# A change to a kernel

A Trainium2 kernel in raw Bass. Each change is traced through the code before it is run; then its result is given, and at the end why.

## The inputs

From the reference program:

~~~python
kernel_name = 'mk_adaln_d2_jaxref_r8_339e1a'
~~~

The reference program's inputs, by name, type and shape:

~~~text
L0_attn_x: float32 [2, 1024, 128]
L0_attn_W_in: float32 [512, 128]
L0_attn_conv_w: float32 [256, 4]
L0_attn_conv_b: float32 [256]
L0_attn_W_x: float32 [96, 256]
L0_attn_W_dt: float32 [256, 64]
L0_attn_b_dt: float32 [256]
L0_attn_A_log: float32 [256, 16]
L0_attn_D_param: float32 [256]
L0_attn_W_out: float32 [128, 256]
L0_ffn_router_w: float32 [8, 128]
L0_ffn_w1: float32 [8, 512, 128]
L0_ffn_b1: float32 [8, 512]
L0_ffn_w2: float32 [8, 128, 512]
L0_ffn_b2: float32 [8, 128]
L0_c: float32 [2, 128]
L0_wmod: float32 [128, 768]
L1_attn_rms_weight: float32 [128]
L1_attn_w_A: float32 [128, 128]
L1_attn_b_A: float32 [128]
L1_attn_w_x: float32 [128, 128]
L1_attn_w_sidegate: float32 [128, 128]
L1_attn_w_output: float32 [128, 128]
L1_attn_w_o: float32 [128, 128]
L1_ffn_router_w: float32 [16, 128]
L1_ffn_router_bias: float32 [16]
L1_ffn_bank_mag: float32 [16, 128, 256]
L1_ffn_bank_freq: float32 [16, 128, 256]
L1_ffn_bank_phase: float32 [16, 256]
L1_ffn_bank_down: float32 [16, 256, 128]
L1_ffn_norm_w: float32 [128]
L1_c: float32 [2, 128]
L1_wmod: float32 [128, 768]
~~~

## The kernel

This version passes the check below. Parts that the changes do not touch are left out, as marked.

~~~python
from contextlib import ExitStack
import concourse.bass as bass
from concourse import mybir
F32 = mybir.dt.float32
BF16 = mybir.dt.bfloat16
I32 = mybir.dt.int32
ALU = mybir.AluOpType
ACT = mybir.ActivationFunctionType
AX = mybir.AxisListType.X
P = 128
BATCH = 2
T = 2048
NTILE = T // P
CHUNK = 512
NCHUNK = T // CHUNK
CT = CHUNK // P
SEQ = T // BATCH
C = 128
DIN = 256
ND = DIN // P
NS = 16
TAPS = 4
PAD = TAPS - 1
R = 64
E0, F0 = 8, 512
E1, H1 = 16, 256
FK0, FK1 = F0 // P, H1 // P
ST0 = (2 * T + E0 * (P - 1)) // P
ST1 = (2 * T + E1 * (P - 1)) // P
XR = 8
AHEAD0 = 13
PACK = (8, 6)
WR = 3
PICKS = 2 * NTILE
XS = T + P
COUNT = 2 * T
ROWS_AHEAD = 5
GT = 4
NG = (ST1 + GT - 1) // GT
NPAIR = (ST1 + 1) // 2
# ... lines 41 to 47 stand in the diff
BIG = 64.0
LOWEST = -3.0e38
MAGIC = 1.5 * 2.0 ** 23
MAGIC_P = P * MAGIC
TURN = 6.283185
PI = 3.141592653589793
SA, CA, GA, SB, CB, GB = range(6)
TP, C_BANK, Y_BANK = 0, 0, 6
DECAY = (1, 2, 5)
FRONT, BACK = 3, 4
XT1, PA, PX, PS, PG, BK1, XT2, SQ1 = range(8)
MOD_AT = E0 * (F0 // P)
PHASE_AT = MOD_AT + 4 * BATCH
SCORE = (SQ1, XT1)
RANK1 = (PA, PX)
TABLE = (PS, XT2)
W0, W1 = 3, 4
STEPS = NCHUNK * NS
PAIRS = STEPS // 2
RING = 4
TAB = 96
# ... lines 69 to 71 left out
    at, out = 0, {}
# ... lines 73 to 78 left out
K, NCONST = columns([("ident", P), ("tri", P), ("sel", NS), ("eiota", E1), ("jiota", ST1),
                     ("reset", E1 * NTILE)])
def adaln_two_layers(nc, x, consts, vecs, w_in, conv_rows, w_x, w_dt, w_out, w1, b1, w2, b2, wmod,
                     w4, wo, mf, phase, down, norm_w, rbias1, out):
    h_dram = nc.dram_tensor("h_dram", (T + 1, C), F32, kind="Internal").ap()
    x_slots = nc.dram_tensor("x_slots", (E1 * XS, C), F32, kind="Internal").ap()
    y_dram = [nc.dram_tensor(f"y_dram{l}", (2 * T + n * P, C), F32, kind="Internal").ap()
              for l, n in enumerate((ST0, ST1))]
# ... lines 87 to 90 left out
    with ctx:
        start_at = 16512
        top = [start_at]
        def place(name, shape, dt=F32, at=None):
            size = 2 if dt == BF16 else 4
            for s in shape[1:]:
                size *= s
            begin = top[0] if at is None else at
            end = begin + (size + 31) // 32 * 32
            if at is None:
                top[0] = end
            assert end <= 229344, (name, end)
            return nc.alloc_sbuf_tensor_at(name, shape, dt, offset=begin), end
        def put(name, shape, dt=F32):
            return place(name, shape, dt)[0]
        def sem(name):
            return ctx.enter_context(nc.semaphore(name))
# ... lines 108 to 111 left out
        hT = put("hT", [P, BATCH, PAD + SEQ])
# ... lines 113 to 122 left out
        phaseT, _ = place("phaseT", [P, E1, FK1], at=ln_at)
# ... lines 124 to 133 left out
        rows_i = put("rows_i", [P, 2, ST1], I32)
# ... lines 135 to 138 left out
        spare = put("spare", [P, ST1])
        NPACK = [(n + w - 1) // w for n, w in zip((ST0, ST1), PACK)]
        tile_f = put("tile_f", [P, max(n * w for n, w in zip(NPACK, PACK))])
        pack_w = put("pack_w", [P, 2, max(PACK)])
        pack_f = put("pack_f", [P, max(NPACK)])
        pack_i = put("pack_i", [P, 2, max(NPACK)], I32)
# ... lines 145 to 149 left out
        modT = put("modT", [P, BATCH, 4])
# ... lines 151 to 156 left out
        b1T, _ = place("b1T", [P, E0, FK0], at=neg_at)
# ... lines 158 to 161 left out
        xcmp = put("xcmp", [P, (ST1 + 1) * E1])
        f0_at = top[0]
        w1r, _ = place("w1r", [P, WR, F0], at=f0_at)
# ... lines 165 to 172 left out
        sq1, e = place("sq1", [P, CHUNK], at=e)
        xnT, e = place("xnT", [P, NCHUNK, CHUNK], at=e)
        assert e <= m_at
        freq, e = place("freq", [P, ST1, H1], at=f0_at)
# ... lines 177 to 191 left out
        wmod_s, _ = place("wmod_s", [P, 2, 6 * C], at=e)
# ... lines 193 to 202 left out
        wout_s, _ = place("wout_s", [P, ND, C], at=e1)
        prod, e = place("prod", [P, RING, ND, CHUNK], at=e)
        carry, e = place("carry", [P, ND, NS], at=e)
        yT, _ = place("yT", [P, ND, CHUNK], at=route_at + E1 * NTILE * 4)
# ... lines 207 to 214 left out
        mf_s, e = place("mf_s", [P, E1, 2 * H1], at=m_at)
# ... lines 216 to 221 left out
        y0 = [None, None]
        y0[0], e = place("y0a", [P, NTILE, C], at=e)
        y0[1], e = place("y0b", [P, NTILE, C], at=e)
        p_hot, e = place("p_hot", [P, 2, P, NTILE], BF16, at=y0_at)
        j_rows, e = place("j_rows", [P, 2, 2 * ST1, NTILE], BF16, at=e)
        j_hot, e = place("j_hot", [P, 2, ST1, NTILE], BF16, at=e)
        p_rep, e = place("p_rep", [P, P, NTILE], BF16, at=e)
        j_rep, e = place("j_rep", [P, ST1, NTILE], BF16, at=e)
        slot_f, e = place("slot_f", [P, 2, NTILE], at=e)
        slot_m, e = place("slot_m", [P, 2, NTILE], at=e)
        tile_of, e = place("tile_of", [P, 2, NTILE], BF16, at=e)
        row_of, e = place("row_of", [P, 2, NTILE], BF16, at=e)
        hi_b, e = place("hi_b", [P, PICKS], BF16, at=e)
        p_iota, e = place("p_iota", [P, P], at=e)
        picked, e = place("picked", [P, ST1], at=e)
        rows_f, e = place("rows_f", [P, 2, ST1], at=e)
        w4_s, e = place("w4_s", [P, 4, C], at=e)
        wo_s, e = place("wo_s", [P, C], at=e)
# ... lines 240 to 256 stand in the diff
        hold = route[:, 0:2 * GT, :].rearrange("p (q a) h -> p q a h", q=2)
        ps = ctx.enter_context(nc.psum_tensor("ps", [P, 8, CHUNK], F32))
        def bank(b, n=1):
            return ps[:, b, :] if n == 1 else ps[:, b:b + n, :]
        def chunk_of(buf, c):
            at = PAD + c % 2 * CHUNK
            return buf[:, c // 2, at:at + CHUNK]
        def decay_of(g, d):
            return bank(DECAY[(2 * g + d) % 3])
        def summed(g):
            c, n = divmod(g, NS)
            return c * NS + (1 if n == 0 else n + 1 if n >= NS - 3 else n if n % 2 == 0 else n + 2)
        def conv_bank(c, d):
            return FRONT if c else (FRONT, 5)[d]
        def dbl_bank(c):
            return FRONT if c else 7
        def dt_bank(d):
            return (FRONT, BACK)[d]
        def out_bank(c):
            return BACK if c + 1 < NCHUNK else FRONT
        def z_bank(c, d):
            return FRONT if c else (FRONT, BACK)[d]
        ident = cst[:, K["ident"]]
        conv_b, b_dt, d_skip = vec[:, V["convb"]], vec[:, V["bdt"]], vec[:, V["dskip"]]
        names = ("in_small in_x in_wmod in_ssm in_w1 in_b1 in_l1 in_nw in_down zeros_set h_saved mod_silu mod_ps mod_done "
 "consts_b ln_stats ln_rstd h_ready hT_ps hT_sb conv_ps z_ps xc_ready zs_ready dbl_ps dtlow_sb "
 "dt_ps dt_taken softp_done dt_ready bcf_ready b_rows_saved z_raw xc_raw c_ps a_ready bu_ready scan_done prod_ready prod_pool "
# ... lines 284 to 290 stand in the diff
        loaded = [sem(f"rows_loaded{u}") for u in range(XR)]
        gathered = [sem(f"gathered{c}") for c in range(NCHUNK)]
        b_loaded = [sem(f"b_loaded{u}") for u in range(BRING)]
# ... lines 294 to 302 stand in the diff
            return lambda j: packs[j // w] // n ** (j % w) % n
        def pair(p):
            return range(2 * p, min(2 * p + 2, ST1))
        def slots_loaded(p):
            u, n = p % SLOT_RINGS, p // SLOT_RINGS
            ring, w = (b_loaded, u) if u < BRING else (c_loaded, u - BRING)
            return ring[w], 16 * len(range(w, PAIRS, BRING)) + 32 * n
        def group(g):
            return slice(GT * g, min(GT * (g + 1), ST1))
        def group_slots(g):
            at = GT * g % (2 * QG * GT)
            return slice(at, at + group(g).stop - group(g).start)
        block = ctx.enter_context(nc.Block())
        @block.sync
        def _(sp):
            sp.dma_start(vec[:, :], vecs).then_inc(S["in_small"], 16)
            sp.dma_start(cst[:, :], consts).then_inc(S["in_small"], 16)
            for c in range(NCHUNK):
                sp.dma_start(x_tok[:, c * CT:(c + 1) * CT, :], x_rows[:, c * CT:(c + 1) * CT, :]).then_inc(S["in_x"], 16)
# ... lines 322 to 362 left out
            expert = experts(sp, 0)
            for j in range(ST0):
                e = expert(j)
                if j >= WR:
                    sp.wait_ge(S["up_ps0"], j - WR + 1)
                sp.dma_start(w1r[:, j % WR, :], w1[:, bass.ds(e, 1), :].rearrange("p a f -> p (a f)")).then_inc(w1_loaded[j % WR], 16)
                if WR <= j < WR + 2 * E1:
                    es = slice((j - WR) // 2, (j - WR) // 2 + 1)
                    if (j - WR) % 2 == 0:
                        sp.dma_start(mf_s[:, es, :], mf[:, es, :]).then_inc(S["in_f1"], 16)
                    else:
                        sp.dma_start(down_s[:, es, :, :], down[:, es, :, :]).then_inc(S["in_down"], 16)
            def load_rows(l, n, c, y):
                if c == 0:
                    for u in range(XR):
                        sp.wait_ge(saved[u], 16 * (rounds(l, u) + len(range(u, n, XR))))
                for k in range(2):
                    at = k * T + c * CHUNK
                    rows = y_dram[l][at:at + CHUNK, :].rearrange("(t p) c -> p t c", p=P)
                    sp.dma_start(y[k][:, c * CT:(c + 1) * CT, :], rows).then_inc(gathered[c], 16)
            for c in range(NCHUNK):
# ... lines 384 to 403 stand in the diff
            sp.wait_ge(S["spread"], 16 * PICKS)
            sp.wait_ge(S["padded"], 16 * E1)
            for p in range(ROWS_AHEAD):
                load_slots(p)
            for p in range(MR, NPAIR + MR):
                if p < NPAIR:
                    load_weights(p)
                if p - MR + ROWS_AHEAD < NPAIR:
                    load_slots(p - MR + ROWS_AHEAD)
            for c in range(NCHUNK):
                load_rows(1, ST1, c, y1)
            for c in range(NCHUNK):
                sp.wait_ge(S["o_final"], c + 1)
                sp.dma_start(out_rows[:, c * CT:(c + 1) * CT, :], x_tok[:, c * CT:(c + 1) * CT, :]).then_inc(S["stored"], 16)
            sp.wait_ge(S["stored"], 16 * NCHUNK)
        @block.gpsimd
        def _(pool):
            chain = [0]
# ... lines 422 to 425 left out
            def take_rows(j):
# ... lines 427 to 431 left out
                pool.indirect_dma_start(xl0[:, j % (2 * XR), :], None, h_dram,
                                        bass.IndirectOffsetOnAxis(ap=rows_i[:, 0, j:j + 1], axis=0)).then_inc(loaded[u], 16)
            def put_rows(l, j, ys, slots, copied):
# ... lines 435 to 438 left out
                pool.indirect_dma_start(y_dram[l], bass.IndirectOffsetOnAxis(ap=rows_i[:, 1, j:j + 1], axis=0),
# ... lines 440 to 443 left out
            for l, n in enumerate((E0, E1)):
                for i in range(PACK[l]):
# ... lines 446 to 454 left out
            pool.memset(hT[:, :, 0:PAD], 0.0).then_inc(S["pad_zeroed"], 1)
            pool.memset(ones_c[:, :], 1.0 / C).then_inc(S["pad_zeroed"], 1)
            def inputs(g):
                c, n = divmod(g, NS)
# ... lines 459 to 493 left out
            for j in range(ST0):
                put_rows(0, j, ys0, XR, j + 3)
                if j + AHEAD0 < ST0:
# ... lines 497 to 503 left out
            def weigh_first(c):
                ts = slice(c * CT, (c + 1) * CT)
                pool.wait_ge(gathered[c], 16 * 2)
                nc.gpsimd.tensor_tensor(y0[0][:, ts, :], y0[0][:, ts, :], wts[:, 0, ts].unsqueeze(2).broadcast_to([P, CT, C]),
                                        ALU.mult).then_inc(S["y_scaled"], 1)
            weigh_first(0)
            weigh_first(1)
            inverse_std(0, "ln1", "rs1")
            weigh_first(2)
            inverse_std(1, "ln1", "rs1")
            weigh_first(3)
            inverse_std(2, "ln1", "rs1")
            inverse_std(3, "ln1", "rs1")
            def spread_rows(c, k):
                pool.wait_ge(S["slots_ready"], c + 1)
                pool.wait_ge(S["rows1"], c + 1)
                for t in range(c * CT, (c + 1) * CT):
                    pool.indirect_dma_start(x_slots, bass.IndirectOffsetOnAxis(ap=slot_i[:, k, t:t + 1], axis=0),
                                            h_tok[:, t, :], None).then_inc(S["spread"], 16)
            inverse_std(0, "ln2", "rs2")
            inverse_std(1, "ln2", "rs2")
            inverse_std(2, "ln2", "rs2")
            spread_rows(0, 0)
            inverse_std(3, "ln2", "rs2")
# ... lines 528 to 532 left out
            for j in range(ST1):
                put_rows(1, j, ys1, 2 * XR, j // 2 + 1)
        @block.scalar
        def _(act):
# ... lines 537 to 542 left out
            def rstd(s, c):
                act.wait_ge(S["ln_stats"], s * NCHUNK + c + 1)
                if s == 0:
                    then(nc.scalar.activation(ln_rs[:, c, :], ln_m2[:, c, :], ACT.Ln, bias=vec_eps(LN_EPS), scale=1.0 / C))
                else:
                    then(nc.scalar.activation(ln_rs[:, c, :], ln_mv[:, c, :, 1], ACT.Ln, bias=vec_eps(LN_EPS)))
                nc.scalar.activation(ln_rs[:, c, :], ln_rs[:, c, :], ACT.Exp, scale=-0.5).then_inc(S["ln_rstd"], 1)
# ... lines 550 to 558 left out
            def columns_first(c):
                act.wait_ge(S["hT_ps"], c + 1)
                act.wait_ge(S["pad_zeroed"], 1)
                nc.scalar.activation(chunk_of(hT, c), bank(TP), ACT.Copy).then_inc(S["hT_sb"], 1)
            def z_copy(c, d):
# ... lines 564 to 566 left out
                nc.scalar.activation(zsT[:, c % 2, d, :], bank(z_bank(c, d)), ACT.Copy).then_inc(S["z_raw"], 1)
            def conv_copy(c, d):
                act.wait_ge(S["conv_ps"], 2 * c + d + 1)
                nc.scalar.activation(xcT[:, c % 2, d, :], bank(conv_bank(c, d)), ACT.Identity,
                                     bias=conv_b[:, d:d + 1]).then_inc(S["xc_raw"], 1)
# ... lines 572 to 587 left out
            def dt_parts(c, d):
# ... lines 589 to 594 left out
                nc.scalar.activation(dtT[:, c % 2, d, :], bank(b), ACT.Relu, bias=b_dt[:, d:d + 1])
                nc.scalar.activation(softp[:, d, :], bank(b), ACT.Abs, bias=b_dt[:, d:d + 1]).then_inc(S["dt_taken"], 1)
            def dt_logs(c, d):
                act.wait_ge(S["dt_taken"], 2 * c + d + 1)
                then(nc.scalar.activation(softp[:, d, :], softp[:, d, :], ACT.Exp, scale=-1.0))
                nc.scalar.activation(bank(dt_bank(d)), softp[:, d, :], ACT.Ln, bias=1.0).then_inc(S["softp_done"], 1)
            def decays(g):
                c, n = divmod(g, NS)
                if n == 0:
                    act.wait_ge(S["dt_ready"], 2 * c + 2)
                for d in range(ND):
                    if 2 * g + d >= 3:
                        act.wait_ge(S["scan_done"], 2 * g + d - 2)
                    nc.scalar.activation(decay_of(g, d), dtT[:, c % 2, d, :], ACT.Exp,
                                         scale=neg_a[:, d, n:n + 1]).then_inc(S["a_ready"], 1)
            def carry_out(g):
                c, n = divmod(g, NS)
                act.wait_ge(S["scan_done"], 2 * g + 2)
                nc.scalar.activation(carry[:, :, n:n + 1], hs[:, g % RING, :, CHUNK - 1:CHUNK], ACT.Copy).then_inc(S["carried"], 1)
            def normed_rows(c):
                act.wait_ge(S["rs1"], c + 1)
                for t in range(CT):
                    ins = nc.scalar.activation(h_tok[:, c * CT + t, :], x_tok[:, c * CT + t, :], ACT.Identity,
                                               bias=ln_nmr[:, c, t:t + 1], scale=ln_rs[:, c, t:t + 1])
                ins.then_inc(S["xhat1"], 1)
            def columns_out(c):
# ... lines 621 to 624 left out
                nc.scalar.activation(hR[:, :], bank(BACK), ACT.Identity, bias=modT0[:, b, 1:2], scale=modT0[:, b, 0:1]).then_inc(S["hT_sb"], 1)
# ... lines 626 to 640 left out
            act.wait_ge(S["modT_ps"], 1)
# ... lines 642 to 644 left out
            for g in range(STEPS):
                c, n = divmod(g, NS)
# ... lines 647 to 663 left out
            act.wait_ge(S["modT_ps"], 2)
            nc.scalar.activation(modT[:, :, :], ps[:, C_BANK, MOD_AT:MOD_AT + BATCH * 4].rearrange("p (b k) -> p b k", k=4), ACT.Copy)
            nc.scalar.activation(phaseT[:, :, :], ps[:, C_BANK, PHASE_AT:PHASE_AT + FK1 * E1].rearrange("p (e k) -> p e k", k=FK1), ACT.Identity,
                                 bias=eps_s[:, 2:3], scale=1.0 / (2 * PI)).then_inc(S["phase_ready"], 1)
# ... lines 668 to 672 left out
            for k in range(2):
                act.wait_ge(S["j_hot_ready"], k + 1)
                nc.scalar.activation(j_rows[:, k, ST0:2 * ST0, :], j_hot[:, k, 0:ST0, :], ACT.Copy,
                                     scale=p_next[:, 0:1]).then_inc(S["lo_ready"], 1)
# ... lines 677 to 679 left out
            def first_half(j):
                e = expert(j)
                act.wait_ge(S["up_ps0"], j + 1)
                for k in range(FK0 // 2):
                    ins = nc.scalar.activation(ht0[:, j % 2, k * P:(k + 1) * P], ps[:, 2 + j % 2, k * P:(k + 1) * P], ACT.Relu,
                                               bias=b1T[:, bass.ds(e, 1), k])
                ins.then_inc(S["first_sb0"], 1)
            act.wait_ge(S["tiles_ready"], 1)
            act.wait_ge(S["b1_ready"], 1)
            expert = experts(act, 0)
            copy_xt0(0)
            copy_xt0(1)
            for j in range(ST0):
                first_half(j)
                if j + 2 < ST0:
                    copy_xt0(j + 2)
            act.wait_ge(S["in_f1"], 16 * E1)
            nc.scalar.activation(mf_s[:, :, H1:2 * H1], mf_s[:, :, H1:2 * H1], ACT.Copy, scale=1.0 / (2 * PI)).then_inc(S["bank_scaled"], 1)
            act.preload_act_table_set(LOG_EXP)
            def normed(c, rs_done, counted, done):
                act.wait_ge(S[rs_done], counted + c + 1)
                for t in range(CT):
                    ins = nc.scalar.activation(h_tok[:, c * CT + t, :], x_tok[:, c * CT + t, :], ACT.Identity,
                                               bias=ln_nmr[:, c, t:t + 1], scale=ln_rs[:, c, t:t + 1])
                ins.then_inc(S[done], 1)
            def columns_in(c):
# ... lines 706 to 712 stand in the diff
            def rms_columns(c):
                act.wait_ge(S["ss_ps"], c + 1)
                then(nc.scalar.activation(xnT[:, c, :], bank(SQ1), ACT.Ln, bias=eps_s[:, 0:1]))
                nc.scalar.activation(xnT[:, c, :], xnT[:, c, :], ACT.Exp, scale=-0.5).then_inc(S["rms1"], 1)
            def columns_router(c):
                b = c // 2
                act.wait_ge(S["t2_ps"], c + 1)
                nc.scalar.activation(chunk_of(hT, c), bank(XT2), ACT.Identity, bias=modT[:, b, 3:4], scale=modT[:, b, 2:3]).then_inc(S["hT2"], 1)
            def sigmoids(c):
                cs = slice(c * CHUNK, (c + 1) * CHUNK)
                act.wait_ge(S["p4_ps"], 4 * c + 2)
                nc.scalar.activation(sideT[:, cs], bank(PS), ACT.Sigmoid).then_inc(S["p4_side"], 1)
                if c + 1 == NCHUNK:
                    columns_router(0)
                act.wait_ge(S["p4_ps"], 4 * c + 3)
                nc.scalar.activation(aT[:, cs], bank(PA), ACT.Sigmoid, bias=vec[:, V["ba"]]).then_inc(S["p4_a"], 1)
                act.wait_ge(S["p4_ps"], 4 * c + 4)
                nc.scalar.activation(gateT[:, cs], bank(PG), ACT.Sigmoid).then_inc(S["p4_gate"], 1)
            def rows_out(c):
                act.wait_ge(S["back_ps"], c + 1)
                nc.scalar.activation(h_tok[:, c * CT:(c + 1) * CT, :].rearrange("p t c -> p (t c)"), bank((PS, PG)[c % 2]),
                                     ACT.Copy).then_inc(S["rows1"], 1)
            def normed_in(c):
                normed(c, "rs1", NCHUNK, "xhat1")
            def normed_out(c):
                normed(c, "rs2", 0, "xhat2")
# ... lines 739 to 765 left out
            counts = [act.value_load(count_i[TAB:TAB + 1, g:g + 1], min_val=0, max_val=T * COUNT + T) for g in range(E1 // 2)]
            for e in range(E1):
                n = counts[e // 2] // COUNT if e % 2 else counts[e // 2] % COUNT
                act.dma_start(x_slots[bass.ds(n + e * XS, P), :], zero_s[:, :]).then_inc(S["padded"], 16)
            def copy_xt1(p):
                n = len(pair(p)) * P
                act.wait_ge(S["xt_ps1"], 2 * p + len(pair(p)) + 2)
                nc.scalar.activation(xt1[:, p % 2, 0:n], ps[:, p % 2, 0:n], ACT.Copy).then_inc(S["xt_sb1"], 1)
            def freq_abs(p):
                g, n = p // 2, len(pair(p))
# ... lines 776 to 781 left out
            def mag_copy(p):
                n, at = len(pair(p)), 2 * p % (2 * QG * GT)
# ... lines 784 to 788 left out
            def softplus_tail(g):
                f = fabs[:, g % 2, 0:group(g).stop - group(g).start, :]
                act.wait_ge(S["up_abs1"], 2 * g + 2)
                nc.scalar.activation(f, f, ACT.Exp, scale=-2 * PI).then_inc(S["soft_e1"], 1)
                act.wait_ge(S["soft_e1"], g + 1)
                nc.scalar.activation(f, f, ACT.Ln, bias=1.0).then_inc(S["soft_l1"], 1)
            def trig(g):
# ... lines 796 to 798 left out
                nc.scalar.activation(freq[:, group(g), :], freq[:, group(g), :], ACT.Sin, scale=-TURN).then_inc(S["trig1"], 1)
# ... lines 800 to 819 left out
            def squares(c):
                act.wait_ge(S["o_mix"], c + 1)
                for t in range(c * CT, (c + 1) * CT):
                    ins = nc.scalar.activation(o1sq[:, t, :], o1[:, t, :], ACT.Square, scale=C ** -0.5, accum_out=ssum[:, t:t + 1])
# ... lines 824 to 826 left out
                then(nc.scalar.activation(ss, ss, ACT.Ln, bias=vec_eps(RMS_EPS2)))
                nc.scalar.activation(ss, ss, ACT.Exp, scale=-0.5).then_inc(S["o_rstd"], 1)
            def weigh_second(c):
                act.wait_ge(gathered[c], 16 * 4)
                for t in range(c * CT, (c + 1) * CT):
                    ins = nc.scalar.activation(y1[0][:, t, :], y1[0][:, t, :], ACT.Copy, scale=wts[:, 0, t:t + 1])
                ins.then_inc(S["y_scaled"], 1)
# ... lines 834 to 841 left out
        def _(pe):
# ... lines 843 to 874 left out
            for lb, (q0, q1) in enumerate(((1, 2), (3, 4), (5, 6), (7, 0))):
                w = wmod_s[:, lb // BATCH, :]
                nc.tensor.matmul(bank(q0), sc_wide[:, lb, :], w[:, 0:CHUNK], start=True, stop=True)
                nc.tensor.matmul(ps[:, q1, 0:2 * C], sc_wide[:, lb, :], w[:, CHUNK:6 * C], start=True, stop=True).then_inc(S["mod_ps"], 1)
            pe.wait_ge(S["mod_done"], 1)
            def z_half(c, d):
# ... lines 881 to 885 left out
                nc.tensor.matmul(bank(z_bank(c, d)), win_s[:, DIN + d * P:DIN + (d + 1) * P], hT[:, b, lo:lo + CHUNK],
                                 start=True, stop=True).then_inc(S["z_ps"], 1)
            def conv(c, d):
# ... lines 889 to 893 left out
                for k in range(TAPS):
                    last = nc.tensor.matmul(bank(conv_bank(c, d)), wconv[:, k, d * P:(d + 1) * P], hT[:, b, lo + k:lo + k + CHUNK],
# ... lines 896 to 902 left out
            def dt_rows(c, d):
# ... lines 904 to 910 left out
                nc.tensor.matmul(bank(dt_bank(d)), wdt_s[:, d * P:(d + 1) * P], dtlow[:, :], start=True, stop=True).then_inc(S["dt_ps"], 1)
            def c_row(g):
                c, n = divmod(g, NS)
                if n == 0:
                    pe.wait_ge(S["bcf_ready"], c + 1)
                nc.tensor.matmul(bank(C_BANK), sel_f[:, n // 2, :], bc_f[:, c % 2, :], start=True, stop=True).then_inc(S["c_ps"], 1)
            def add_up(g):
                n = g % NS
                for d in range(ND):
                    last = nc.tensor.matmul(bank(Y_BANK + d), ident, prod[:, g % RING, d, :], start=n == 0, stop=n == NS - 1)
                last.then_inc(S["sum_done"], 1)
            def skip(c, d):
                nc.tensor.matmul(bank(Y_BANK + d), diag_d[:, d, :], xcT[:, c % 2, d, :], start=False, stop=False)
# ... lines 924 to 934 left out
            def rows_back(c):
                pe.wait_ge(S["xhat1"], c + 1)
# ... lines 937 to 961 left out
            last.then_inc(S["modT_ps"], 1)
            pe.wait_ge(S["hT_sb"], NCHUNK)
            c_row(0)
            for k in range(PAIRS):
                c, m = divmod(k, NS // 2)
# ... lines 967 to 999 left out
            last.then_inc(S["modT_ps"], 1)
# ... lines 1001 to 1003 left out
            table(0, ST0)
# ... lines 1005 to 1007 left out
            def up0(j):
                pe.wait_ge(S["xt_sb0"], j + 1)
                pe.wait_ge(w1_loaded[j % WR], 16 * (j // WR + 1))
# ... lines 1011 to 1013 left out
                for k in range(FK0):
                    b, at = 2 + k // 2 * 2 + j % 2, k % 2 * P
                    last = nc.tensor.matmul(ps[:, b, at:at + P], w1r[:, j % WR, k * P:(k + 1) * P], xt0[:, j % 2, :], start=True, stop=True)
                last.then_inc(S["up_ps0"], 1)
            def down0(j):
# ... lines 1019 to 1023 left out
                for k in range(FK0):
                    last = nc.tensor.matmul(ps[:, 6 + j % 2, 0:C], ht0[:, j % 2, k * P:(k + 1) * P],
                                            w2_s[:, bass.ds(e, 1), k, :].rearrange("p a c -> p (a c)"), start=k == 0, stop=k == FK0 - 1)
# ... lines 1027 to 1030 left out
            expert = experts(pe, 0)
            turn_x(0)
            turn_x(1)
            for j in range(ST0):
                up0(j)
                if j + 2 < ST0:
# ... lines 1037 to 1039 left out
            down0(ST0 - 1)
            pe.wait_ge(S["prep_done"], 1)
            def rows_in(c):
                pe.wait_ge(S["xhat1"], NCHUNK + c + 1)
                if c:
                    pe.wait_ge(S["sq1"], c)
                for t in range(CT):
                    last = nc.tensor.transpose(ps[:, XT1, t * P:(t + 1) * P], h_tok[:, c * CT + t, :], ident)
                last.then_inc(S["t1_ps"], 1)
            def mean_square(c):
                pe.wait_ge(S["sq1"], c + 1)
                if c:
                    pe.wait_ge(S["xn1"], c)
                nc.tensor.matmul(bank(SQ1), ones_c[:, :], sq1[:, :], start=True, stop=True).then_inc(S["ss_ps"], 1)
            def project_in(c, first=0, end=4):
                pe.wait_ge(S["xn1"], c + 1)
                for m, b, free in ((1, PX, "b_gated"), (2, PS, "p4_side"), (0, PA, "p4_a"), (3, PG, "p4_gate"))[first:end]:
                    if c:
                        pe.wait_ge(S[free], c)
                    nc.tensor.matmul(bank(b), w4_s[:, m, :], xnT[:, c, :], start=True, stop=True).then_inc(S["p4_ps"], 1)
            def project_back(c):
                pe.wait_ge(S["gated_y"], c + 1)
                if c:
                    pe.wait_ge(S["x1_added"], c)
                h = chunk_of(hT, c)
# ... lines 1065 to 1069 left out
                last.then_inc(S["o1_ps"], 1)
            def rows_router(c):
                pe.wait_ge(S["xhat2"], c + 1)
                if c:
                    pe.wait_ge(S["hT2"], c)
                for t in range(CT):
                    last = nc.tensor.transpose(ps[:, XT2, t * P:(t + 1) * P], h_tok[:, c * CT + t, :], ident)
                last.then_inc(S["t2_ps"], 1)
            def score_second(c):
                pe.wait_ge(S["hT2"], c + 1)
                pe.wait_ge(S["xn1"], NCHUNK)
                if c >= 2:
                    pe.wait_ge(S["logit_sb"], NCHUNK + c - 1)
                h = chunk_of(hT, c)
# ... lines 1084 to 1086 left out
            def rows_modulated(c):
                if c < 2:
                    pe.wait_ge(S[("p4_side", "p4_gate")[c]], NCHUNK)
                else:
                    pe.wait_ge(S["rows1"], c - 1)
                h = chunk_of(hT, c)
# ... lines 1093 to 1095 left out
            def ranks_second(c):
                b, n = RANK1[c % 2], CT + (c + 1 == NCHUNK)
                if c < 2:
                    pe.wait_ge(S[("p4_a", "b_gated")[c]], NCHUNK)
                else:
                    pe.wait_ge(S["slots_ready"], c - 1)
                for t in range(c * CT):
                    rows = mask_b[:, t * E1:(t + 1) * E1].unsqueeze(1).broadcast_to([P, n, E1])
                    nc.tensor.matmul(ps[:, b, 0:n * E1].rearrange("p (t e) -> p t e", e=E1), ones_b[:, :], rows, start=t == 0, stop=False)
                pe.wait_ge(S["mask_ready"], c + 2)
                m = mask_b[:, c * CT * E1:(c + 1) * CT * E1]
                nc.tensor.matmul(ps[:, b, 0:CT * E1], under_b[:, :], m, start=c == 0, stop=False)
                for t in range(1, n):
                    last = nc.tensor.matmul(ps[:, b, t * E1:n * E1], ones_b[:, :], m[:, 0:(n - t) * E1], start=False, stop=t == n - 1)
                last.then_inc(S["rank_ps"], 1)
# ... lines 1111 to 1117 left out
            mean_square(3)
            project_in(0)
            project_in(1)
            project_back(0)
            project_in(2)
            project_back(1)
            project_in(3, 0, 2)
            rows_router(0)
            project_in(3, 2, 4)
            score_second(0)
            project_back(2)
            rows_modulated(0)
            ranks_second(0)
            project_back(3)
            rows_router(1)
            score_second(1)
            rows_modulated(1)
            rows_router(2)
            ranks_second(1)
# ... lines 1137 to 1146 stand in the diff
            def turn_pair(p):
                done, base = slots_loaded(p)
                pe.wait_ge(done, base + 16 * len(pair(p)))
                for j in pair(p):
                    nc.tensor.transpose(ps[:, p % 2, j % 2 * P:(j % 2 + 1) * P], xl1[:, j % (2 * XR), :], ident).then_inc(S["xt_ps1"], 1)
# ... lines 1152 to 1158 stand in the diff
                    if half == 0 and p >= 2:
                        pe.wait_ge(S["mag_sb1"], p - 1)
                    for j in pair(p):
                        for k in range(FK1):
                            at, row = (j % 2 * FK1 + k) * P, half * H1 + k * P
                            last = nc.tensor.matmul(ps[:, b + p % 2 * 2, at:at + P], mfr[:, j % (2 * MR), row:row + P],
                                                    xt1[:, p % 2, j % 2 * P:(j % 2 + 1) * P], start=True, stop=True)
                    last.then_inc(S[done], 1)
            def down_pair(p):
                pe.wait_ge(S["hid1"], p // 2 + 1)
                if p >= 2:
                    pe.wait_ge(S["dn_sb1"], p - 1)
                for j in pair(p):
                    e = expert1(j)
                    for k in range(FK1):
                        last = nc.tensor.matmul(ps[:, 6 + p % 2, j % 2 * C:(j % 2 + 1) * C], mag[:, j % (2 * QG * GT), k * P:(k + 1) * P],
                                                down_s[:, bass.ds(e, 1), k, :].rearrange("p a c -> p (a c)"), start=k == 0, stop=k == FK1 - 1)
                last.then_inc(S["dn_ps1"], 1)
# ... lines 1177 to 1193 left out
        def _(dve):
# ... lines 1195 to 1212 left out
            def modulate(c, scale, shift):
                h = h_tok[:, c * CT:(c + 1) * CT, :]
                wide = lambda k: mod[:, 0, c // 2, k, :].unsqueeze(1).broadcast_to([P, CT, C])
                then(nc.vector.tensor_tensor(h, h, wide(scale), ALU.mult))
# ... lines 1217 to 1224 left out
            def inverse_std(c):
                dve.wait_ge(S["ln_rstd"], NCHUNK + c + 1)
                nc.vector.scalar_tensor_tensor(out=ln_nmr[:, c, :], in0=ln_mv[:, c, :, 0], scalar=-1.0, in1=ln_rs[:, c, :],
                                               op0=ALU.mult, op1=ALU.mult).then_inc(S["rs1"], 1)
# ... lines 1229 to 1244 left out
            def best_second(c):
# ... lines 1246 to 1273 left out
                nc.vector.scalar_tensor_tensor(out=slot_i[:, :, ts], in0=best_e[:, :, ts], scalar=float(XS), in1=rank_f[:, :, ts],
# ... lines 1275 to 1294 left out
            def scales(st):
                j3 = cst[:, K["jiota"]]
                p8 = p_iota[:, :].rearrange("p (a b) -> p a b", b=E1)
                then(nc.vector.scalar_tensor_tensor(out=p8, in0=j3[:, 0:P // E1].unsqueeze(2).broadcast_to([P, P // E1, E1]), scalar=-float(E1),
                                                    in1=cst[:, K["eiota"]].unsqueeze(1).broadcast_to([P, P // E1, E1]), op0=ALU.mult, op1=ALU.subtract))
                nc.vector.tensor_copy(hi_b[:, :], j3[:, 0:PICKS])
                then(nc.vector.tensor_copy(p_rep[:, :, :], p_iota[:, :].unsqueeze(2).broadcast_to([P, P, NTILE])))
                then(nc.vector.tensor_scalar(j_rep[:, 0:st, :], j3[:, 0:st].unsqueeze(2).broadcast_to([P, st, NTILE]), float(P), None, ALU.mult))
# ... lines 1303 to 1347 left out
            def packed(l, of, out):
                g, w = NPACK[l], PACK[l]
                packs = of[TAB:TAB + 1, 0:g * w].rearrange("p (g i) -> p g i", i=w)
                then(nc.vector.tensor_tensor(packs, packs, pack_w[TAB:TAB + 1, l, 0:w].unsqueeze(1).broadcast_to([1, g, w]), ALU.mult))
                then(nc.vector.tensor_reduce(pack_f[TAB:TAB + 1, 0:g], packs, axis=AX, op=ALU.add))
                return nc.vector.tensor_copy(out, pack_f[TAB:TAB + 1, 0:g])
            def tile_list(l, e_n, st):
                cmp = xcmp[TAB:TAB + 1, 0:st * e_n].rearrange("p (j e) -> p j e", e=e_n)
                ends = tiles_e[TAB:TAB + 1, 1, 1:e_n + 1].unsqueeze(1).broadcast_to([1, st, e_n])
                then(nc.vector.scalar_tensor_tensor(out=cmp, in0=cst[TAB:TAB + 1, K["jiota"]][:, 0:st].unsqueeze(2).broadcast_to([1, st, e_n]),
                                                    scalar=float(P), in1=ends, op0=ALU.mult, op1=ALU.is_ge))
                then(nc.vector.tensor_reduce(tile_f[TAB:TAB + 1, 0:st], cmp, axis=AX, op=ALU.add))
                if l:
                    inner = inner_f[TAB:TAB + 1, 0:st]
                    then(nc.vector.tensor_tensor(cmp, cmp, ends, ALU.mult))
                    then(nc.vector.tensor_reduce(inner, cmp, axis=AX, op=ALU.max))
                    then(nc.vector.scalar_tensor_tensor(out=inner, in0=inner, scalar=-1.0 / P, in1=cst[TAB:TAB + 1, K["jiota"]][:, 0:st],
                                                        op0=ALU.mult, op1=ALU.add))
                    then(nc.vector.scalar_tensor_tensor(out=inner, in0=tile_f[TAB:TAB + 1, 0:st], scalar=float(e_n), in1=inner,
                                                        op0=ALU.is_lt, op1=ALU.mult))
                    then(packed(1, inner_f, inner_i[TAB:TAB + 1, :]))
                then(nc.vector.tensor_scalar(tile_f[TAB:TAB + 1, 0:st], tile_f[TAB:TAB + 1, 0:st], float(e_n - 1), None, ALU.min))
                packed(l, tile_f, pack_i[TAB:TAB + 1, l, 0:NPACK[l]]).then_inc(S["tiles_ready"], 1)
# ... lines 1371 to 1414 left out
            for lb, (q0, q1) in enumerate(((1, 2), (3, 4), (5, 6), (7, 0))):
                dve.wait_ge(S["mod_ps"], lb + 1)
                m = mod[:, lb // BATCH, lb % BATCH, :, :].rearrange("p k c -> p (k c)")
                nc.vector.tensor_copy(m[:, 0:CHUNK], bank(q0))
# ... lines 1419 to 1442 left out
            def dt_and_u(c, d):
                q = c % 2
                dve.wait_ge(S["softp_done"], 2 * c + d + 1)
                then(nc.vector.tensor_tensor(dtT[:, q, d, :], dtT[:, q, d, :], bank(dt_bank(d)), ALU.add))
# ... lines 1447 to 1449 left out
            def scans(g):
                c, n = divmod(g, NS)
                dve.wait_ge(S["bu_ready"], g + 1)
                if g >= RING:
                    dve.wait_ge(S["carried"], carries(g - RING + 1))
# ... lines 1455 to 1458 left out
                if c % 2:
                    dve.wait_ge(S["carried"], carries(g))
# ... lines 1461 to 1465 left out
            def products(g):
# ... lines 1467 to 1470 left out
                nc.vector.tensor_tensor(prod[:, g % RING, :, :], hs[:, g % RING, :, :],
                                        bank(C_BANK).unsqueeze(1).broadcast_to([P, ND, CHUNK]),
                                        ALU.mult).then_inc(S["prod_ready"], 1)
            def gate_y(c):
# ... lines 1475 to 1478 left out
                nc.vector.tensor_tensor(yT[:, :, :], bank(Y_BANK, 2), zsT[:, c % 2, :, :], ALU.mult).then_inc(S["y_ready"], 1)
            def add_x(c):
                dve.wait_ge(S["o_ps"], c + 1)
                xs = x_tok[:, c * CT:(c + 1) * CT, :]
                nc.vector.tensor_tensor(xs, xs, bank(out_bank(c)).rearrange("p (t c) -> p t c", c=C), ALU.add).then_inc(S["x_added"], 1)
# ... lines 1484 to 1494 left out
            for g in range(STEPS):
                c, n = divmod(g, NS)
# ... lines 1497 to 1507 left out
            scales(ST0)
# ... lines 1509 to 1514 left out
            one_hots(0, ST0)
            tile_list(0, E0, ST0)
            table_rows(0, ST0)
# ... lines 1518 to 1520 left out
            def second_half(j):
                e = expert(j)
                dve.wait_ge(S["up_ps0"], j + 1)
                for k in range(FK0 // 2, FK0):
                    ins = nc.vector.tensor_scalar(ht0[:, j % 2, k * P:(k + 1) * P], ps[:, 4 + j % 2, k % 2 * P:(k % 2 + 1) * P],
                                                  b1T[:, bass.ds(e, 1), k], 0.0, ALU.add, ALU.max)
                ins.then_inc(S["second_sb0"], 1)
            def bias_down(j):
# ... lines 1529 to 1532 left out
                nc.vector.tensor_tensor(ys0[:, j % XR, :], ps[:, 6 + j % 2, 0:C], b2_s[:, bass.ds(e, 1), :].rearrange("p a c -> p (a c)"),
                                        ALU.add).then_inc(S["dn_sb0"], 1)
            def attention_weights():
# ... lines 1536 to 1542 left out
                nc.vector.tensor_tensor(diag_g[:, :, :], ga, ident.unsqueeze(1).broadcast_to([P, BATCH, P]), ALU.mult).then_inc(S["prep_done"], 1)
            dve.wait_ge(S["tiles_ready"], 1)
            expert = experts(dve, 0)
            second_half(0)
            for j in range(ST0):
                if j + 1 < ST0:
# ... lines 1549 to 1554 left out
            def mix(c, l, y, o):
                if l == 0:
                    dve.wait_ge(S["y_scaled"], c + 1)
# ... lines 1558 to 1562 left out
                else:
                    dve.wait_ge(S["y_scaled"], NCHUNK + c - 1)
# ... lines 1565 to 1568 left out
            def experts_in(c):
# ... lines 1570 to 1574 left out
                moments(c, "ln1")
            def rms_scale(c):
                dve.wait_ge(S["rms1"], c + 1)
                nc.vector.tensor_tensor(xnT[:, c, :], xnT[:, c, :], chunk_of(hT, c), ALU.mult).then_inc(S["xn1"], 1)
            def gated_scan(c):
                cs = slice(c * CHUNK, (c + 1) * CHUNK)
                dve.wait_ge(S["p4_side"], c + 1)
                nc.vector.tensor_tensor(bT[:, cs], bank(PX), sideT[:, cs], ALU.mult).then_inc(S["b_gated"], 1)
                dve.wait_ge(S["b_gated"], c + 1)
                dve.wait_ge(S["p4_a"], c + 1)
                then(nc.vector.tensor_tensor_scan(scanT[:, cs], aT[:, cs], bT[:, cs], scanT[:, c * CHUNK - 1:c * CHUNK] if c % 2 else 0.0,
                                                  ALU.mult, ALU.add))
                dve.wait_ge(S["p4_gate"], c + 1)
                nc.vector.tensor_tensor(gateT[:, cs], gateT[:, cs], scanT[:, cs], ALU.mult).then_inc(S["gated_y"], 1)
            def attention_in(c):
                xs = x_tok[:, c * CT:(c + 1) * CT, :]
                dve.wait_ge(S["o1_ps"], c + 1)
                nc.vector.tensor_tensor(xs, xs, bank(BK1).rearrange("p (t c) -> p t c", c=C), ALU.add).then_inc(S["x1_added"], 1)
                dve.wait_ge(S["x1_added"], c + 1)
                moments(c, "ln2")
            experts_in(0)
            experts_in(1)
            experts_in(2)
            rms_scale(0)
            experts_in(3)
            rms_scale(1)
            rms_scale(2)
            rms_scale(3)
            gated_scan(0)
            gated_scan(1)
            attention_in(0)
            gated_scan(2)
            attention_in(1)
            gated_scan(3)
            dve.wait_ge(S["in_nw"], 32)
            best_second(0)
# ... lines 1611 to 1617 stand in the diff
            totals = ps[:, RANK1[(NCHUNK - 1) % 2], CT * E1:(CT + 1) * E1]
            then(nc.vector.tensor_copy(count_f[TAB:TAB + 1, :], totals[TAB:TAB + 1, :]))
            two = count_f[TAB:TAB + 1, :].rearrange("p (g i) -> p i g", i=2)
            nc.vector.scalar_tensor_tensor(out=count_i[TAB:TAB + 1, :], in0=two[:, 1, :], scalar=float(COUNT), in1=two[:, 0, :],
# ... lines 1622 to 1627 stand in the diff
            weights(1, E1)
            dve.wait_ge(S["tiles_ready"], 2)
            dve.wait_ge(S["phase_ready"], 1)
            expert1 = experts(dve, 1)
            def take_up(p):
                dve.wait_ge(S["up_abs1"], p + 1)
                for j in pair(p):
                    e = expert1(j)
                    ins = nc.vector.scalar_tensor_tensor(out=freq[:, j, :].rearrange("p (k s) -> p k s", s=P),
                                                         in0=ps[:, 2 + p % 2 * 2, j % 2 * H1:(j % 2 + 1) * H1].rearrange("p (k s) -> p k s", s=P),
                                                         scalar=0.0,
                                                         in1=phaseT[:, bass.ds(e, 1), :].rearrange("p a k -> p (a k)").unsqueeze(2).broadcast_to([P, FK1, P]),
                                                         op0=ALU.max, op1=ALU.add)
                ins.then_inc(S["up_sb1"], 1)
            def argument(g):
                f = freq[:, group(g), :]
                dve.wait_ge(S["soft_l1"], g + 1)
                dve.wait_ge(S["up_sb1"], 2 * g + 2)
                nc.vector.scalar_tensor_tensor(out=f, in0=fabs[:, g % 2, 0:f.shape[1], :], scalar=1.0 / (2 * PI), in1=f,
# ... lines 1647 to 1658 left out
            def copy_y(p):
                dve.wait_ge(S["dn_ps1"], p + 1)
                for j in pair(p):
                    if j >= 2 * XR:
                        dve.wait_ge(saved[j % XR], 16 * (rounds(1, j % XR) + j // XR - 1))
                n, at = len(pair(p)), 2 * p % (2 * XR)
                nc.vector.tensor_copy(ys1[:, at:at + n, :].rearrange("p t c -> p (t c)"), ps[:, 6 + p % 2, 0:n * C]).then_inc(S["dn_sb1"], 1)
# ... lines 1666 to 1717 left out
def kernel(**inputs):
# ... lines 1719 to 1737 left out
    consts[:, K["jiota"]] = np.arange(ST1)
# ... lines 1739 to 1771 left out
~~~

## The check

Each version is built for the chip and then run in the instruction-level simulator with its race detector on. The run must end, and the outputs must be finite and agree with the reference within bounds. A version can fail by a data race, a semaphore race, a deadlock, NaN or inf, wrong values, a read of memory that it has not written, or a refusal by the build. The simulator fills memory that was never written with NaN and refuses most reads of bytes that still belong to an earlier tile.

## Change 1, to the kernel above

~~~diff
--- before.py
+++ after.py
@@ -41,7 +41,7 @@
 QG = 3
 QP = 2 * QG
 QUARTERS = NG // QG
-MR = 3
+MR = 4
 LN_EPS = 1e-5
 RMS_EPS1 = 1e-5
 RMS_EPS2 = 1e-6
@@ -240,17 +240,17 @@
         wo_g, e = place("wo_g", [P, BATCH, C], at=e)
         under_b, e = place("under_b", [P, P], BF16, at=e)
         inner_f, e = place("inner_f", [P, NPACK[1] * PACK[1]], at=e)
-        inner_i, e = place("inner_i", [P, NPACK[1]], I32, at=e)
         count_f, e = place("count_f", [P, E1], at=e)
         count_i, e = place("count_i", [P, E1 // 2], I32, at=e)
         eiota_big, e = place("eiota_big", [P, E1], at=e)
         best_e, e = place("best_e", [P, 2, NTILE], at=e)
         rank_f, e = place("rank_f", [P, 2, NTILE], at=e)
         rank_e, e = place("rank_e", [P, 2, CT * E1], at=e)
-        slot_i, e = place("slot_i", [P, 2, NTILE], I32, at=e)
+        slot_i, pick_end = place("slot_i", [P, 2, NTILE], I32, at=e)
         mfr, e = place("mfr", [P, 2 * MR, 2 * H1], at=w_end)
         mag, e = place("mag", [P, 2 * QG * GT, H1], at=e)
         ys1, e = place("ys1", [P, 2 * XR, C], at=e)
+        inner_i, _ = place("inner_i", [P, NPACK[1]], I32, at=max(e, pick_end))
         xl1, e = place("xl1", [P, 2 * XR, C], at=h_at)
         assert e <= hT_at
         fabs, e = place("fabs", [P, 2, GT, H1], at=hT_at)
@@ -284,7 +284,7 @@
  "sum_done y_ready o_ps x_added logit_ps logit_sb neg_ready pad_zeroed "
  "mask_ready rank_ps pick_exp pick_exp_done tiles_ready j_hot_ready p_hot_ready hi_ready lo_ready table_ps rows_ready "
  "xt_ps0 xt_sb0 up_ps0 first_sb0 second_sb0 dn_ps0 dn_sb0 b1_ready "
- "modT_ps prep_done y_scaled ln1 rs1 rms1 rs2 xhat1 t1_ps hT1 sq1 ss_ps xn1 o1_ps x1_added ln2 xhat2 t2_ps hT2 rows1 p4_ps p4_a p4_side p4_gate gated_y b_gated carried in_f1 "
+ "modT_ps prep_done y_scaled ln1 rs1 rms1 rs2 xhat1 t1_ps sq1 ss_ps xn1 o1_ps x1_added ln2 xhat2 t2_ps hT2 rows1 p4_ps p4_a p4_side p4_gate gated_y b_gated carried in_f1 "
  "xt_ps1 xt_sb1 freq_ps1 mag_ps1 up_abs1 mag_sb1 up_sb1 soft_e1 soft_l1 theta1 whole1 turned1 trig1 hid1 dn_ps1 dn_sb1 "
  "o_mix o_sq o_rstd o_final stored slots_ready back_ps spread padded counts_ready act_chain dve_chain pool_chain phase_ready bank_scaled w_scaled").split()
         S = {n: sem(n) for n in names}
@@ -294,9 +294,10 @@
         c_loaded = [sem(f"c_loaded{u}") for u in range(CRING)]
         saved = [sem(f"rows_out{u}") for u in range(XR)]
         w1_loaded = [sem(f"w1_loaded{u}") for u in range(WR)]
+        mf_loaded = w1_loaded + [sem("mf_loaded")]
+        mf_base = [16 * len(range(u, ST0, WR)) for u in range(WR)] + [0]
         def rounds(l, u):
             return l * len(range(u, ST0, XR))
-        w1_rounds = [len(range(u, ST0, WR)) for u in range(WR)]
         def experts(engine, l):
             n, w = (E0, E1)[l], PACK[l]
             packs = [engine.value_load(pack_i[TAB:TAB + 1, l, g:g + 1], min_val=0, max_val=n ** w - 1) for g in range(NPACK[l])]
@@ -384,20 +385,29 @@
                 load_rows(0, ST0, c, y0)
             sp.wait_ge(S["tiles_ready"], 2)
             sp.wait_ge(S["bank_scaled"], 1)
-            expert1 = experts(sp, 1)
-            inners = [sp.value_load(inner_i[TAB:TAB + 1, g:g + 1], min_val=0, max_val=E1 ** PACK[1] - 1) for g in range(NPACK[1])]
+            packs, inners = {}, {}
+            def expert1(j):
+                g, i = divmod(j, PACK[1])
+                if g not in packs:
+                    packs[g] = sp.value_load(pack_i[TAB:TAB + 1, 1, g:g + 1], min_val=0, max_val=E1 ** PACK[1] - 1)
+                return packs[g] // E1 ** i % E1
+            def inner(j):
+                g, i = divmod(j, PACK[1])
+                if g not in inners:
+                    inners[g] = sp.value_load(inner_i[TAB:TAB + 1, g:g + 1], min_val=0, max_val=E1 ** PACK[1] - 1)
+                return inners[g] // E1 ** i % E1
             def load_weights(p):
                 if p >= MR:
                     sp.wait_ge(S["mag_ps1"], p - MR + 1)
                 for j in pair(p):
                     e = expert1(j)
-                    sp.dma_start(mfr[:, j % (2 * MR), :], mf_s[:, bass.ds(e, 1), :].rearrange("p a f -> p (a f)")).then_inc(w1_loaded[p % MR], 16)
+                    sp.dma_start(mfr[:, j % (2 * MR), :], mf_s[:, bass.ds(e, 1), :].rearrange("p a f -> p (a f)")).then_inc(mf_loaded[p % MR], 16)
             def load_slots(p):
                 if p >= SLOT_RINGS:
                     sp.wait_ge(S["xt_ps1"], 2 * (p - SLOT_RINGS) + 4)
                 done, _ = slots_loaded(p)
                 for j in pair(p):
-                    row = expert1(j) * XS + inners[j // PACK[1]] // E1 ** (j % PACK[1]) % E1 * P
+                    row = expert1(j) * XS + inner(j) * P
                     sp.dma_start(xl1[:, j % (2 * XR), :], x_slots[bass.ds(row, P), :]).then_inc(done, 16)
             for p in range(MR):
                 load_weights(p)
@@ -706,7 +716,7 @@
                 b = c // 2
                 act.wait_ge(S["t1_ps"], c + 1)
                 act.wait_ge(S["prep_done"], 1)
-                nc.scalar.activation(chunk_of(hT, c), bank(XT1), ACT.Identity, bias=modT[:, b, 1:2], scale=modT[:, b, 0:1]).then_inc(S["hT1"], 1)
+                nc.scalar.activation(chunk_of(hT, c), bank(XT1), ACT.Identity, bias=modT[:, b, 1:2], scale=modT[:, b, 0:1])
                 if c:
                     act.wait_ge(S["ss_ps"], c)
                 nc.scalar.activation(sq1[:, :], bank(XT1), ACT.Square, bias=modT[:, b, 1:2], scale=modT[:, b, 0:1]).then_inc(S["sq1"], 1)
@@ -1137,10 +1147,10 @@
             score_second(2)
             rows_modulated(2)
             rows_router(3)
+            ranks_second(2)
             score_second(3)
+            ranks_second(3)
             rows_modulated(3)
-            ranks_second(2)
-            ranks_second(3)
             table(1, ST1)
             pe.wait_ge(S["tiles_ready"], 2)
             expert1 = experts(pe, 1)
@@ -1152,7 +1162,7 @@
             def up_pair(p):
                 pe.wait_ge(S["xt_sb1"], p + 1)
                 u = p % MR
-                pe.wait_ge(w1_loaded[u], 16 * (w1_rounds[u] + 2 * (p // MR) + len(pair(p))))
+                pe.wait_ge(mf_loaded[u], mf_base[u] + 16 * (2 * (p // MR) + len(pair(p))))
                 if p >= 2:
                     pe.wait_ge(S["up_sb1"], p - 1)
                 for half, b, done in ((1, 2, "freq_ps1"), (0, 3, "mag_ps1")):
@@ -1611,7 +1621,6 @@
             attention_in(2)
             attention_in(3)
             best_second(1)
-            scales(ST1)
             best_second(2)
             best_second(3)
             nc.vector.tensor_tensor(route[:, 8, 0:NTILE], m12[:, 1, :], m12[:, 0, :], ALU.subtract).then_inc(S["pick_exp"], 1)
@@ -1622,6 +1631,7 @@
                                            op0=ALU.mult, op1=ALU.add).then_inc(S["counts_ready"], 1)
             tile_ends(E1, totals)
             tile_list(1, E1, ST1)
+            scales(ST1)
             slots_second()
             one_hots(1, ST1)
             table_rows(1, ST1)
~~~

### Trace

1. The diff, hunk by hunk.
 - `MR` goes from 3 to 4, so `mfr` is `[P, 8, 512]`.
 - `inner_i` moves from the pick area to `max(e, pick_end)` behind `ys1`; `count_f` through `slot_i` slide down 32 bytes.
 - The semaphore `hT1` is dropped.
 - `mf_loaded` is `w1_loaded` plus one new semaphore, with `mf_base` in place of `w1_rounds`.
 - SP reads `pack_i` and `inner_i` lazily.
 - ACT `columns_in` loses its `hT1` increment.
 - On PE, `ranks_second(2)` moves before `score_second(3)`, and `ranks_second(3)` before `rows_modulated(3)`.
 - `up_pair` waits on `mf_loaded`.
 - On DVE, `scales(ST1)` moves from after `best_second(1)` to after `tile_list`.

2. Constants. ST0 = 5112//128 = 39, ST1 = 6128//128 = 47, NG = 12, NPAIR = 24, NPACK = [5, 8]. Pair 23 holds only j = 46.

3. Do the weight semaphores add up? Layer 0 increments `w1_loaded[j % WR]` once per j, 13 times each, so `mf_base` is [208, 208, 208, 0]. Pair 0 waits for 208+32 on ring 0. Pair 3 waits for 0+32 on the new one. Pair 4 waits for 208+64 on ring 0. Pair 23 is ring 3 with 23//4 = 5 and waits for 160+16 = 176; pairs 3, 7, 11, 15 and 19 give 160 and the single load 16. The counts meet exactly.

4. Can a later load on one ring help an earlier wait? The Trainium skill's DMA page says that two DMAs sharing a semaphore make only the full total meaningful. `load_weights(p)` waits `mag_ps1 >= p - 3`, so pair p-4 has already passed its full-count wait and finished its matmuls. The two loads of one pair are awaited together. Pair 0 adds to rings 0 to 2 after layer 0; `tiles_ready` 2 lies behind all of layer 0's matmuls, so those increments were consumed. This also covers reuse of `mfr` slots: j % 8 repeats four pairs later.

5. Does the SP loop still serve every pair? The prologue loads weights 0..3 and slots 0..4. At p = 4, weights 4 waits `mag_ps1 >= 1`, then slots 5 loads. At p = 12, weights 12 waits for 9 and slots 13 follows. At p = 22 slots 23 loads, and p = 23 loads the last weights; p = 24..27 do nothing. Slots p follow weights p-1, which needs up_pair(p-5). PE turning a pair or two ahead is well past that, so no cycle forms.

6. Lazy reads: who could overwrite the bytes before a late read? `pack_i` comes from `put` and keeps its place. `inner_i` was in the pick area, which `mag` or `ys1` may cover; it is now 32 bytes starting at or after both ends. Its writer is `tile_list` through `packed(1, inner_f, inner_i[...])`, ordered by `then`, before the last copy raises `tiles_ready`. SP waits `tiles_ready >= 2` before any read. The new address lies above `mfr`, `mag`, `ys1` and the pick buffers, so late reads find the same values.

7. Space and overlap of the larger `mfr`. It grows from 12288 to 16384 bytes, and `mag` (24576) and `ys1` (8192) move up by 4096. The definitions of `w_end` and `y0_at` are left out, so the total cannot be formed. Does the extra 4096 reach a live pick buffer while SP loads pairs 0 to 3? The pick area begins with `p_hot`, which DVE writes after `tiles_ready` in both orders. The relation of `w_end` to it is not printed, so this stays a residual risk; nothing visible shows an overlap.

8. `hT1` removal. Does a reader of hT lose its order? The next ACT instruction on the same queue increments `sq1`; the skill's PSUM page calls the ScalarE queue strict FIFO. `mean_square` waits `sq1`, then `ss_ps`, `rms1`, and DVE's `rms_scale` reads `chunk_of(hT, c)` after `rms1`. PE reads follow `xn1`. No printed line waits on `hT1`. The total number of semaphores is unchanged.

9. PE reorder: can it cycle? `ranks_second(2)` waits `slots_ready >= 1` and `mask_ready >= 4`. One mask count is from layer 0, so that is `best_second(2)`, fed by `score_second(2)`, issued earlier. `score_second(3)` follows, and `ranks_second(3)` waits `mask_ready >= 5`, fed by `score_second(3)`. What does `rows_modulated(3)` delay? It waits `rows1 >= 2`, and its `back_ps` 4 releases `rows_out(3)` and then `rows1` 4 for chunk 3's spread. A cycle would need mask 3 to depend on `rows_out(3)`. The ACT sequence between lines 739 and 765 is left out; the printed dependencies do not show one.

10. PSUM banks after the reorder. Ranks 2 and 3 use banks 1 and 2, rows 3 uses bank 4, scores 7 and 0, transposes 6. These are disjoint, and each `start=True` clears only its own bank. `table(1, ST1)` uses bank 6, and remains after all of them. Bank 4 is next written by `up_pair(1)`, which waits `xt_sb1 >= 2`; that comes from ACT's later `copy_xt1`, behind `rows_out(3)` on the ACT queue. Bank 2 is read by DVE as `totals` before `tiles_ready` 2, which PE awaits before `up_pair(0)`. No collision.

11. `scales(ST1)` move. It writes `p_iota`, `hi_b`, `p_rep` and `j_rep`. The printed body of `tile_list` reads none of these. The users are in `one_hots`, still later. Inside `scales` the p_iota product is under `then` before `p_rep` copies it, and the final op is under `then` too. The only shift is that it now runs beside SP's first weight loads, as `one_hots` does; that leads back to step 7.

12. Does the fabs overlay at `hT_at` suffer from the later `rows_modulated(3)` read of hT? `freq_abs` follows `freq_ps1`, raised by later PE matmuls, and PE matmuls complete in program order. Closed.

13. Forecast: the riskiest new access is the enlarged `mfr` written by SP beside DVE's late pick work. No printed line contradicts its placement, and its slot reuse is closed by `sp.wait_ge(S["mag_ps1"], p - MR + 1)`. Next is the delayed `rows_modulated(3)`. Every count that can be run meets its wait, so a pass is expected, with the unprinted layout as the main doubt.

Verdict before the run: it passes the check (chance of passing: 75 in 100).

### Result

The version passed the check. It also gave the right result on a Trainium2 chip.

## Why change 1 passed

A near version failed with a data race:

~~~text
RaceCondition: Single-core race (core 0)
READ(inner_i_163) without proper synchronization with prior op WRITE(ys1_173) which is DVE instruction #790, but this READ is only synchronized with DVE instructions through #779.
Prior Instruction I-12145 : DVE TensorCopy wait:S[dn_ps1]>=5 out=[dt.float32@ys1_173_set+1024:[[2048, 128], [1, 256]]] in=[dt.float32@ps_set+3072:[[4096, 128], [1, 256]]]  update:S[dn_sb1]++1
Current Instruction I-1681 :  SP TensorLoad out=[R[SP_tmp_load_inner_i_163_1680]] in=[dt.int32@inner_i_163_set+773:[[8, 1], [1, 1]]] 
~~~

From that version to this one:

~~~diff
--- before.py
+++ after.py
@@ -241,5 +241,4 @@
         under_b, e = place("under_b", [P, P], BF16, at=e)
         inner_f, e = place("inner_f", [P, NPACK[1] * PACK[1]], at=e)
-        inner_i, e = place("inner_i", [P, NPACK[1]], I32, at=e)
         count_f, e = place("count_f", [P, E1], at=e)
         count_i, e = place("count_i", [P, E1 // 2], I32, at=e)
@@ -248,8 +247,9 @@
         rank_f, e = place("rank_f", [P, 2, NTILE], at=e)
         rank_e, e = place("rank_e", [P, 2, CT * E1], at=e)
-        slot_i, e = place("slot_i", [P, 2, NTILE], I32, at=e)
+        slot_i, pick_end = place("slot_i", [P, 2, NTILE], I32, at=e)
         mfr, e = place("mfr", [P, 2 * MR, 2 * H1], at=w_end)
         mag, e = place("mag", [P, 2 * QG * GT, H1], at=e)
         ys1, e = place("ys1", [P, 2 * XR, C], at=e)
+        inner_i, _ = place("inner_i", [P, NPACK[1]], I32, at=max(e, pick_end))
         xl1, e = place("xl1", [P, 2 * XR, C], at=h_at)
         assert e <= hT_at
~~~

The version most easily breaks where SP reads `inner_i` late. The change replaces the up-front list of `inners` by `inner(j)`, whose `sp.value_load(inner_i[TAB:TAB + 1, g:g + 1], ...)` is issued only when a slot load first needs word g, while later stages already run. The bytes must therefore stay untouched until the last word is read. The line that keeps this is `inner_i, _ = place("inner_i", [P, NPACK[1]], I32, at=max(e, pick_end))`: it starts at or after the end of `ys1` and of the pick buffers.

The near version kept `inner_i` between `inner_f` and `count_f`, in bytes that `ys1` covers. Its message names exactly that pair: DVE's TensorCopy into `ys1`, which waits `dn_ps1` >= 5 and is `copy_y(4)`, against an SP TensorLoad of `inner_i`. SP was synchronized with DVE only through #779, the write is #790, and no wait joins them. In the kernel before the change all eight words were loaded before `load_slots(0)`, so no slot row, and hence no layer-1 result in `ys1`, could precede a read.

The added ring is also sound: `mf_base` gives 208, 208, 208, 0, and each `up_pair` waits for the full count. The rule comes from the message and the code.

The trace in hindsight. The forecast was right. Step 6 decided it: it named the late read, the possible cover by `ys1`, and the placement that prevents it. Step 13 ranks `mfr` as riskiest, yet the near version's failure lay at `inner_i`.

The constants of step 2 hold. Step 4 slips in one sentence: "Pair 0 adds to rings 0 to 2" is false, since `load_weights(0)` increments only `mf_loaded[0]`; it is pairs 0, 1 and 2 that add to rings 0, 1 and 2. The step's conclusion does not change.

Steps 7 and 9 rested on left-out lines; the run settles, for the simulator, the enlarged `mfr` against pick data and the PE order.

To carry over. When up-front register loads become lazy, check that the source bytes are not shared with a buffer written later in the same phase; an early read may have been all that made the overlap safe.
